# A change to a kernel

A Trainium2 kernel in raw Bass. Each change is traced through the code before it is run; then its result is given, and at the end why.

## The inputs

From the reference program:

~~~python
kernel_name = 'mk_vit_tower_d1_tok_img768_r4_8bcfc3'
~~~

The reference program's inputs, by name, type and shape:

~~~text
x: float32 [64, 3, 224, 224]
L0_tok_W: float32 [768, 192]
L0_tok_b: float32 [192]
L0_tok_pos_table: float32 [197, 192]
L0_tok_class_token: float32 [1, 1, 192]
L0_attn_w_qkv: float32 [576, 192]
L0_attn_b_qkv: float32 [576]
L0_attn_w_proj: float32 [192, 192]
L0_attn_b_proj: float32 [192]
L0_ffn_w1: float32 [192, 96]
L0_ffn_b1: float32 [96]
L0_ffn_w2: float32 [96, 8]
L0_ffn_b2: float32 [8]
L0_ffn_down_w: float32 [8, 192, 256]
L0_ffn_down_b: float32 [8, 256]
L0_ffn_up_w: float32 [8, 256, 192]
L0_ffn_gamma: float32 [192]
L0_ffn_beta: float32 [192]
~~~

## The kernel

This version passes the check below. Parts that the changes do not touch are left out, as marked.

~~~python
from contextlib import ExitStack
import numpy as np
import concourse.bass as bass
from concourse import mybir
F32 = mybir.dt.float32
BF16 = mybir.dt.bfloat16
F16 = mybir.dt.float16
I32 = mybir.dt.int32
U32 = mybir.dt.uint32
ALU = mybir.AluOpType
ACT = mybir.ActivationFunctionType
AXL = mybir.AxisListType
RMAX = bass.bass_isa.ReduceOp.max
B, C_IMG, HW, PATCH = 64, 3, 224, 16
D = 192
SIDE = HW // PATCH
SEQ = SIDE * SIDE + 1
TOK = B * SEQ
HEADS, HD = 12, 16
SLOT = 32
GRP = 3
# ... lines 22 to 28 stand in the diff
LN_EPS = 1e-5
TOPK_EPS = 1e-8
MAGIC = 12582912.0
D1 = D - 128
KB = D1 + 3
SPAD = 256
PCOL = 200
BLK = 512
NBLK = TOK // BLK
TAIL = TOK % 128
ZW = D + 4
TROWS = 256
REGION = (NBLK + 1) * BLK + TROWS
ZROWS = EXP * REGION + TROWS
YROWS = (NBLK + 1) * BLK
NTILES = 108
NOWHERE = 1 << 24
R = 6
LAG = 2
WSCALE = 64.0
COUPLES = B // 2
UNITS = 10
TILES = 37
ROUND = 2 * UNITS
LAST_UNIT = UNITS - 1
LASTS = 36
LAST_AT = 34
STAMP = 69
ORDER_MAX = (0, 1, 2, 6, 9, 7, 3, 8, 4, 5)
ORDER_OUT = (0, 1, 2, 3, 6, 7, 8, 9, 4, 5)
PARTS = 3 * LASTS
VP = 2 * HEADS * SLOT
VW = 2 * VP + 2 * D
def need(eng, sem, value):
    if isinstance(value, int) and value <= 0:
        return
    eng.wait_ge(sem, value)
def need_apart(eng, sem, value, tick):
    need(eng, sem, value)
    if not isinstance(value, int):
        eng.sem_inc(tick, 1)
def repeat(eng, n, body, first=1):
    for i in range(first):
        body(i, False)
    with eng.Fori(first, n - 1) as i:
        body(i, False)
    body(n - 1, True)
def size(u):
    return 4 if u < 8 else u - 6
def at(u):
    return 4 * u if u < 9 else 34
def tiles_before(order, v):
    return sum(size(order[x % UNITS]) for x in range(v))
def lasts_before(order, v):
    return sum(order[x % UNITS] == LAST_UNIT for x in range(v))
def earlier(i, v, slots):
    back = [x for x in range(v - 1, v - 1 - ROUND, -1) if (x % ROUND) % slots == v % slots][0]
    return (i, back) if back >= 0 else (i - 1, back + ROUND)
def columns(flat, u):
    if u < 6:
        g, x = u // 2, u % 2
        return flat[:, 12 * x:12 * x + 12].rearrange("p (b y) -> p b y", y=6)[:, :, 2 * g:2 * g + 2]
    if u < 8:
        return flat[:, 24 + 6 * (u - 6):30 + 6 * (u - 6)].rearrange("p (b y) -> p b y", y=3)[:, :, 0:2]
    return flat[:, 24 + 6 * (u - 8):30 + 6 * (u - 8)].rearrange("p (b y) -> p b y", y=3)[:, :, 2]
def places(u):
    if u < 6:
        return [(k, 12 * (u % 2) + 6 * (k // 2) + 2 * (u // 2) + k % 2) for k in range(4)]
    if u < 8:
        return [(k, 24 + 6 * (u - 6) + 3 * (k // 2) + k % 2) for k in range(4)]
    if u == 8:
        return [(0, 26), (2, 29)]
    return [(0, LASTS), (1, 32), (2, 35)]
def stamped(tile, s, m):
    v = tile[:, s, m].rearrange("p (g x) -> p g x", x=STAMP)[:, :, 0:60]
    return v.rearrange("p g (a y) -> p g a y", y=15)[:, :, :, 0:5]
def ends(tile, s, m):
    v = tile[:, s].rearrange("p g (m t) -> p g m t", m=2)[:, :, m, 192:SEQ]
    return v.rearrange("p g (o t) -> p g o t", o=1).broadcast_to([128, GRP, 4, 5])
def rows_mask(mask):
    return mask[:].rearrange("p (o a q) -> p o a q", o=1, q=1).broadcast_to([128, GRP, 4, 5])
def whole(h, m):
    g, a = h // 4, h % 4
    return 4 * (2 * g + a // 2) + 2 * (a % 2) + m
def rest(h):
    g, a = h // 4, h % 4
    return 24 + 2 * a + g if g < 2 else 32 + a + a // 2
def quantise_inverse(dve, link, out_scale, out_inverse, maximum):
    link(dve.tensor_scalar(out_scale, maximum, 1.0 / QMAX, FLOOR, ALU.mult, ALU.max))
    link(dve.reciprocal(out_inverse, out_scale))
def turn_maxima(nc, p, bank, values, n, sem):
    nc.tensor.transpose(bank[0:n, 0:128], values, p.idf[:]).then_inc(sem, 1)
def spread_maxima(nc, p, bank, n, sem):
    nc.tensor.matmul(bank[:, 128:128 + n], p.ones3[0:n, :], p.diag[0:n, 0:n], start=True, stop=True).then_inc(sem, 1)
def reduce_maxima(dve, p, bank, n, link, row):
    link(dve.tensor_reduce(p.col(row, 0, n), bank[0:n, 0:128], op=ALU.max, axis=AXL.X))
    link(dve.tensor_scalar(p.diag[0:n, 0:n], p.idf[0:n, 0:n], p.col(row, 0, n), None, ALU.mult))
def make_link(eng, sem, start=0):
    count = [start]
    def link(ins):
        count[0] += 1
        ins.then_inc(sem, 1)
        eng.wait_ge(sem, count[0])
    return link
class Program:
    def __init__(self, nc, ctx, ins, out):
        self.nc, self.ins, self.out = nc, ins, out
        self.ctx = ctx
        self.early, self.earlier = ExitStack(), []
        f = F32
        sb = self.sb
        self.hD = nc.dram_tensor("h_rows", (B, SEQ, D), F32, kind="Internal").ap()
        self.h2D = nc.dram_tensor("h2_rows", (B, SEQ, D), F32, kind="Internal").ap()
        self.qD = nc.dram_tensor("q_ints", (COUPLES, 128, 2 * GRP, SEQ), BF16, kind="Internal").ap()
        self.kD = nc.dram_tensor("k_ints", (COUPLES, 128, 2 * GRP, SEQ), BF16, kind="Internal").ap()
        self.vD = nc.dram_tensor("v_ints", (COUPLES, 128, VW), BF16, kind="Internal").ap()
        self.idf = sb("ident_f32", [128, 128], f)
        self.idb = sb("ident_bf16", [128, 128], BF16)
        self.sc = sb("scalars", [128, 48], f)
        self.wp0 = sb("w_proj_q0", [128, D], BF16)
        self.wp1 = sb("w_proj_q1", [KB, D], BF16)
        self.base = sb("list_base", [128, EXP], F32)
        self.ones3 = sb("ones_f32", [3, 128], f)
        self.diag = sb("maxima_diagonal", [3, 3], f)
        self.zs = nc.dram_tensor("listed_rows", (ZROWS, ZW), F32, kind="Internal").ap()
        self.yD = nc.dram_tensor("expert_sums", (2 * YROWS, D), F32, kind="Internal").ap()
    def sb(self, name, shape, dt, ctx=None):
        return (ctx or self.ctx).enter_context(self.nc.sbuf_tensor(name, shape, dt))
    def ps(self, name, shape, dt, ctx):
        return ctx.enter_context(self.nc.psum_tensor(name, shape, dt))
    def sems(self, ctx, prefix, names):
        sems = [ctx.enter_context(self.nc.semaphore(f"{prefix}_{n}")) for n in names.split()]
        if ctx is self.early:
            self.earlier += sems
        return sems
    def far(self, ctx, name, shape, dt):
        return ctx.enter_context(self.nc.sbuf_tensor(name, shape, dt, side="right"))
    def col(self, n, p0=0, p1=128):
        return self.sc[p0:p1, n:n + 1]
(C_ZMAX, C_WMAX, C_PMAX, C_SX, C_SW, C_SP, C_IX, C_IW, C_IP, C_SXW, C_QM, C_KM, C_VM, C_SQ, C_SK, C_SV,
 C_IQ, C_IK, C_IV, C_CQ, C_CK, C_CV, C_ALPHA, C_NALPHA, C_LMIN, C_SA, C_LNSA, C_IALPHA, C_SAV, C_OM, C_SO,
# ... lines 170 to 182 stand in the diff
        p.early, "a", "w_in pos_in id_s pos_s mm_done h_ready st_done ag_done mv_done h_out cls_out cls_st w_max tick_v")
    x_in = p.sems(p.early, "a", " ".join(f"x_in{k}" for k in range(SLOTS)))
    p.id_s, p.mm_done, p.ag_done, p.pos_s = id_s, mm_done, ag_done, pos_s
    PAIRED = B // 2
    ROUNDS = PAIRED // SLOTS
    by_half = lambda v: v.rearrange("p (a n) -> p a n", a=2)
    h4 = p.h[:].rearrange("p (a n) d -> p a n d", a=2)
    mv4 = p.mv[:].rearrange("p (a n) d -> p a n d", a=2)
# ... lines 191 to 199 stand in the diff
        def body(i, last):
            for s in range(SLOTS):
                n = SLOTS * i + s
                sp.wait_ge(mm_done, 2 * n + 2)
                if not last:
                    load(sp, i + 1, s, 0)
                sp.wait_ge(h_ready, 2 * n + 2)
                for a in range(2):
                    sp.dma_start(p.hD[bass.ds(n + a * PAIRED, 1), 1:, :].rearrange("o (h p) d -> p (o h) d", p=HALF),
                                 p.h[:, bass.ds(2 * (n + a * PAIRED), 2), :]).then_inc(h_out, 16)
        repeat(sp, ROUNDS, body)
# ... lines 211 to 217 stand in the diff
        act.dma_start(bias[:], I["L0_tok_b"].rearrange("(o d) -> o d", o=1).broadcast_to([HALF, D])).then_inc(pos_in, 16)
        act.dma_start(p.cls[:], I["L0_tok_class_token"].rearrange("a b d -> (a b) d").broadcast_to([128, D])).then_inc(pos_in, 16)
        act.dma_start(crow[:], pos[0:1, :].broadcast_to([128, D])).then_inc(pos_in, 16)
        for s in range(1, SLOTS):
            load(act, 0, s, 1)
        w = I["L0_attn_w_qkv"]
        act.dma_start(p.w_rows[:, 0:4, :], w[0:512, :].rearrange("(t o) c -> o t c", o=128)).then_inc(p.qkv_in, 16)
        act.dma_start(p.w_rows[0:64, 4, :], w[512:576, :]).then_inc(p.qkv_in, 16)
        act.dma_start(p.w_tail[:, 0, :], I["L0_attn_w_proj"][0:128, :]).then_inc(p.qkv_in, 16)
        act.dma_start(p.w_tail[0:64, 1, :], I["L0_attn_w_proj"][128:192, :]).then_inc(p.qkv_in, 16)
        act.dma_start(p.b_rows[D1:KB], I["L0_attn_b_qkv"].rearrange("(o d) -> o d", o=1).broadcast_to([3, 3 * D])).then_inc(p.qkv_in, 16)
        act.wait_ge(pos_s, 2)
        act.dma_start(p.hD[:, 0, :], p.cls[0:B, :]).then_inc(cls_out, 16)
        def body(i, last):
            for s in range(SLOTS):
                if not last:
                    act.wait_ge(mm_done, 2 * (SLOTS * i + s) + 2)
                    load(act, i + 1, s, 1)
        repeat(act, ROUNDS, body)
        act.wait_ge(cls_out, 16)
    def gpsimd(pool):
        pool.memset(p.idf[:], 0.0).then_inc(id_s, 1)
        pool.wait_ge(id_s, 1)
        pool.affine_select(out=p.idf[:], in_=p.idf[:], compare_op=ALU.not_equal, fill=1.0, base=0,
                           pattern=[[-1, 128]], channel_multiplier=1).then_inc(id_s, 1)
        pool.wait_ge(id_s, 2)
        pool.tensor_copy(p.idb[:], p.idf[:]).then_inc(id_s, 1)
        pool.memset(p.ones3[:], 1.0).then_inc(id_s, 1)
        pool.iota(p.base[:], pattern=[[REGION, EXP]], base=0, channel_multiplier=0,
                  allow_small_or_imprecise_dtypes=True).then_inc(id_s, 1)
    def tensor(pe):
        pe.wait_ge(id_s, 5)
# ... lines 250 to 273 stand in the diff
        link(dve.memset(p.sc[:], 0.0))
        link(dve.memset(p.col(C_EPS), LN_EPS))
        link(dve.memset(p.mx[:], 0.0))
        dve.wait_ge(pos_in, 64)
        dve.tensor_tensor(posb[:], posb[:], bias[:].rearrange("p (o d) -> p o d", o=1).broadcast_to([HALF, 2, D]), ALU.add).then_inc(pos_s, 1)
        dve.tensor_tensor(p.cls[:], p.cls[:], crow[:], ALU.add).then_inc(pos_s, 1)
        dve.wait_ge(pos_s, 2)
        cst = p.cst
        link(dve.bn_stats(cst[:, 0:6], p.cls[:]))
        link(dve.bn_aggr(cst[:, 6:8], cst[:, 0:6]))
        link(dve.tensor_reduce(cst[:, 8:9], p.cls[:], op=ALU.max, axis=AXL.X))
        link(dve.tensor_reduce(cst[:, 9:10], p.cls[:], op=ALU.min, axis=AXL.X))
        def weight_maxima():
            pm, w_rows, w_tail = p.pm, p.w_rows, p.w_tail
            dve.wait_ge(p.qkv_in, 80)
            link(dve.tensor_reduce(pm[:, 1:2], w_rows[:, 0:4, :], op=ALU.max, axis=AXL.XY, apply_absolute_value=True))
            link(dve.tensor_reduce(cst[0:64, 12:13], w_rows[0:64, 4, :], op=ALU.max, axis=AXL.X, apply_absolute_value=True))
            link(dve.tensor_tensor(pm[0:64, 1:2], pm[0:64, 1:2], cst[0:64, 12:13], ALU.max))
            link(dve.tensor_reduce(pm[:, 2:3], w_tail[:, 0, :], op=ALU.max, axis=AXL.X, apply_absolute_value=True))
            link(dve.tensor_reduce(cst[0:64, 13:14], w_tail[0:64, 1, :], op=ALU.max, axis=AXL.X, apply_absolute_value=True))
            link(dve.tensor_tensor(pm[0:64, 2:3], pm[0:64, 2:3], cst[0:64, 13:14], ALU.max))
            dve.sem_inc(w_max, 1)
        def weight_integers():
            dve.wait_ge(p.red, 2)
            link(dve.tensor_scalar(p.sc[:, C_SW:C_SW + 2], bank[:, 128:130], 1.0 / QMAX, FLOOR, ALU.mult, ALU.max))
            link(dve.reciprocal(p.sc[:, C_IW:C_IW + 2], p.sc[:, C_SW:C_SW + 2]))
            for v, rows, k in ((p.w_rows[:, 0:4], 128, C_IW), (p.w_rows[0:64, 4:5], 64, C_IW),
                               (p.w_tail[:, 0:1], 128, C_IP), (p.w_tail[0:64, 1:2], 64, C_IP)):
                link(dve.tensor_scalar(v, v, p.col(k, 0, rows), MAGIC, ALU.mult, ALU.add))
                link(dve.tensor_scalar(v, v, MAGIC, None, ALU.subtract))
            dve.sem_inc(p.w_ok, 1)
        def body(i, last):
            for s in range(SLOTS):
                n = SLOTS * i + s
                for h in range(2):
                    t = 2 * n + h
                    at = bass.ds(t, 1)
                    row = h4[:, :, at, :].rearrange("p a o d -> p a (o d)")
                    dve.wait_ge(mm_done, t + 1)
                    dve.tensor_tensor(row, mm[h][0:HALF, :, 0:D], posb[:, h:h + 1, :].broadcast_to([HALF, 2, D]),
                                      ALU.add).then_inc(h_ready, 1)
                    dve.wait_ge(h_ready, t + 1)
                    need(dve, ag_done, t - 1)
                    top = by_half(p.hmax[:])[:, :, at].rearrange("p a o -> p (a o)")
                    low = by_half(p.hmin[:])[:, :, at].rearrange("p a o -> p (a o)")
                    dve.tensor_reduce(top, row, op=ALU.max, axis=AXL.X)
                    for a in range(2):
                        ins = dve.bn_stats(st6[:, h, a, :], row[:, a])
                    ins.then_inc(st_done, 1)
                    dve.tensor_reduce(low, row, op=ALU.min, axis=AXL.X)
                    need(dve, mv_done, t - 1)
                    need_apart(dve, st_done, t + 1, tick_v)
                    for a in range(2):
                        ins = dve.bn_aggr(mv[:, h, a, :], st6[:, h, a, :])
# ... lines 328 to 341 stand in the diff
def normalise(p, c):
    nc, I = p.nc, p.ins
    NT = 2 * B
    rstd = p.sb("rstd", [HALF, NT], F32, c)
    t0 = p.sb("row_tmp0", [HALF, NT], F32, c)
    t1 = p.sb("row_tmp1", [HALF, NT], F32, c)
    cw0 = p.sb("w_qkv0", [128, 3 * D], BF16, c)
    bpart = p.sb("bias_parts", [KB, 4, 3 * D], BF16, c)
    y = p.sb("y", [HALF, 2, 2, D], F32, c)
    cy = p.sb("class_y", [128, D], F32, c)
    cst, pm, mx = p.cst, p.pm, p.mx
    pa = [p.ps(f"pa{k}", [128, 512], F32, c) for k in range(2)]
    pq = p.ps("pq", [128, 5, 512], F32, c)
    bank = p.ps("maxima", [128, 512], F32, c)
    (chain, chain_a, w_t, w_out, ones_ok, b_ok, bch, y_ready, t_done, x_ready, cls_t, cls_turned,
     q_done, q_max, red2, eps_ok, max_ok, rows_ok, tick_t) = p.sems(
        p.early, "b", "chain chain_a w_t w_out ones_ok b_ok bch y_ready t_done x_ready cls_t cls_turned "
        "q_done q_max red2 eps_ok max_ok rows_ok tick_t")
    PAIRS = PB // 2
    DOUBLES = ([((q, j), (q, j + 1)) for q in range(PAIRS) for j in (0, 2)]
               + [((q, 4), (q + 1, 4)) for q in range(0, PAIRS, 2)])
    ND = len(DOUBLES)
    CUTS = [ND * w // PB for w in range(PB + 1)]
    def chunk(j):
        return min(128, 3 * D - j * 128)
    x0, x1 = p.x0, p.x1
    cw1 = p.cw1
    def gpsimd(pool):
        def ones(g):
            pool.memset(x1[D1:KB, g * PB:(g + 1) * PB, :], 1.0).then_inc(ones_ok, 1)
        pool.wait_ge(p.mm_done, B)
        ones(0)
        pool.wait_ge(ones_ok, 1)
        link = make_link(pool, bch)
        rows = slice(D1, KB)
        x = p.b_rows[rows]
        pool.wait_ge(rows_ok, 1)
        link(pool.tensor_scalar(x, x, p.col(C_IX, D1, KB), p.col(C_IW, D1, KB), ALU.mult, ALU.mult))
        for j in range(3):
            link(pool.tensor_copy(bpart[rows, j], x))
            if j < 2:
                link(pool.tensor_tensor(x, x, bpart[rows, j], ALU.subtract))
        for j in range(3):
            link(pool.tensor_scalar(bpart[rows, j], bpart[rows, j], p.idf[rows, D1 + j:D1 + j + 1], None, ALU.mult))
        link(pool.tensor_tensor(bpart[rows, 3], bpart[rows, 0], bpart[rows, 1], ALU.add))
        link(pool.tensor_tensor(cw1[rows], bpart[rows, 3], bpart[rows, 2], ALU.add))
        pool.sem_inc(b_ok, 1)
        for g in range(1, NG):
            ones(g)
        pool.wait_ge(ones_ok, NG)
        pool.wait_ge(w_out, 6)
        for to, w in ((p.wslot0, cw0), (p.wslot1, cw1)):
            for t in range(2):
                link(pool.tensor_copy(to[:].rearrange("p g a w -> p (g a) w")[:, :, HD * t:HD * t + HD],
                                      w[:, t * D:(t + 1) * D].rearrange("p (s d) -> p s d", d=HD)))
        link(pool.tensor_copy(p.wv0[:], cw0[:, 2 * D:3 * D]))
    def scalar(act):
        act.wait_ge(eps_ok, 1)
        act.activation(t1[:], p.mv[:, :, 1], ACT.Sqrt, bias=p.col(C_EPS, 0, HALF)).then_inc(chain_a, 1)
        act.activation(cst[:, 10:11], cst[:, 7:8], ACT.Sqrt, bias=p.col(C_EPS)).then_inc(chain_a, 1)
        act.wait_ge(w_t, 1)
        act.copy(cw0[:, 0:512], pq[:, 2, :]).then_inc(w_out, 1)
        act.copy(cw1[0:D1, 0:512], pq[0:D1, 3, :]).then_inc(w_out, 1)
        act.copy(cw0[:, 512:3 * D], pq[:, 4, 0:64]).then_inc(w_out, 1)
        act.copy(cw1[0:D1, 512:3 * D], pq[0:D1, 4, 64:128]).then_inc(w_out, 1)
        act.copy(p.wp0[:], pq[:, 4, 128:128 + D]).then_inc(w_out, 1)
        act.copy(p.wp1[0:D1], pq[0:D1, 4, 128 + D:512]).then_inc(w_out, 1)
        act.wait_ge(rows_ok, 1)
        def normal(i, s, w2):
            t = PB * (2 * i + s) + w2
            b = w2 % 2
            need(act, t_done, t - 1)
            for u in range(2):
                at = 2 * t + u
                ins = act.activation(y[:, b, u, :], p.h[:, bass.ds(at, 1), :].rearrange("p o d -> p (o d)"),
                                     ACT.Identity, scale=rstd[:, bass.ds(at, 1)], bias=t0[:, bass.ds(at, 1)])
            ins.then_inc(y_ready, 1)
        normal(0, 0, 0)
        def body(i, last):
            for s in range(2):
# ... lines 422 to 429 left out
    def tensor(pe):
# ... lines 431 to 444 left out
        turn_maxima(nc, p, bank, pm[:, 0:1], 1, p.red)
        pe.wait_ge(max_ok, 2)
        spread_maxima(nc, p, bank, 1, p.red)
# ... lines 448 to 450 left out
        def turn(i, s, w2):
# ... lines 452 to 455 left out
            for u in range(2):
                cols = slice(u * HALF, (u + 1) * HALF)
                nc.tensor.transpose(pa[b][:, cols], y[:, b, u, 0:128], p.idf[0:HALF, 0:HALF])
                cols = slice(256 + u * HALF, 256 + (u + 1) * HALF)
                done = nc.tensor.transpose(pa[b][0:D1, cols], y[:, b, u, 128:D], p.idf[0:HALF, 0:HALF])
# ... lines 461 to 474 left out
        def body(i, last):
            for s in range(2):
                for w2 in range(PB):
# ... lines 478 to 483 left out
                    if isinstance(i, int) and i == 0 and s == 1 and w2 == 0:
                        pe.wait_ge(w_out, 6)
                        pe.wait_ge(b_ok, 1)
                    if s or not (isinstance(i, int) and i == 0):
# ... lines 488 to 493 left out
        turn_maxima(nc, p, bank, pm[:], 3, red2)
        pe.wait_ge(max_ok, 4)
        spread_maxima(nc, p, bank, 3, red2)
    def vector(dve):
        link = make_link(dve, chain)
        dve.sem_inc(eps_ok, 1)
# ... lines 500 to 510 left out
        link(dve.tensor_tensor(pm[:, 0:1], cst[:, 8:9], cst[:, 10:11], ALU.mult))
        link(dve.tensor_reduce(cst[0:HALF, 11:12], t0[:], op=ALU.max, axis=AXL.X))
        link(dve.tensor_tensor(pm[0:HALF, 0:1], pm[0:HALF, 0:1], cst[0:HALF, 11:12], ALU.max))
        dve.sem_inc(max_ok, 1)
        dve.wait_ge(p.red, 3)
        reduce_maxima(dve, p, bank, 1, link, C_TOP)
        dve.sem_inc(max_ok, 1)
        dve.wait_ge(p.red, 4)
        link(dve.tensor_scalar(p.col(C_SX), bank[:, 128:129], 1.0 / QMAX, FLOOR, ALU.mult, ALU.max))
        link(dve.reciprocal(p.col(C_IX), p.col(C_SX)))
        link(dve.tensor_scalar(rstd[:], rstd[:], p.col(C_IX, 0, HALF), None, ALU.mult))
        link(dve.scalar_tensor_tensor(out=t0[:], in0=mean, scalar=-1.0, in1=rstd[:], op0=ALU.mult, op1=ALU.mult))
        dve.sem_inc(rows_ok, 1)
# ... lines 524 to 526 left out
        dve.sem_inc(cls_t, 1)
# ... lines 528 to 531 left out
        def spread(i, s, w2):
# ... lines 533 to 535 left out
            for dst, src, rows in ((x0, pa[b][:, 0:2 * HALF], 128), (x1, pa[b][0:D1, 256:256 + 2 * HALF], D1)):
                to = dst[0:rows, bass.ds(t, 1), 1:SEQ].rearrange("p o x -> p (o x)")
                ins = dve.tensor_scalar(to, src, MAGIC, MAGIC, ALU.add, ALU.subtract)
            ins.then_inc(x_ready, 1)
        def maxima(g, d):
            dve.wait_ge(q_done, ND * g + d + 1)
            (q, j), _ = DOUBLES[d]
            to = mx[0:chunk(j), bass.ds(g, 1), j:j + 2, q] if j < 4 else mx[0:chunk(j), bass.ds(g, 1), j, q:q + 2]
            dve.tensor_reduce(to.rearrange("p o k -> p (o k)"), pq[0:chunk(j), 2 * (d % 2):2 * (d % 2) + 2, 0:2 * SEQ],
                              op=ALU.max, axis=AXL.X, apply_absolute_value=True).then_inc(q_max, 1)
        def body(i, last):
            for s in range(2):
                for w2 in range(PB):
                    spread(i, s, w2)
                    if s or not (isinstance(i, int) and i == 0):
# ... lines 551 to 557 left out
        link(dve.tensor_copy(pm[:, 0:1], cst[:, 0:1]))
        link(dve.tensor_tensor(pm[0:64, 0:1], pm[0:64, 0:1], cst[0:64, 1:2], ALU.max))
        link(dve.tensor_copy(pm[:, 1:2], cst[:, 2:3]))
        link(dve.tensor_tensor(pm[64:128, 1:2], pm[64:128, 1:2], cst[64:128, 1:2], ALU.max))
        link(dve.tensor_tensor(pm[:, 2:3], cst[:, 3:4], cst[:, 4:5], ALU.max))
        dve.sem_inc(max_ok, 1)
        dve.wait_ge(red2, 1)
        reduce_maxima(dve, p, bank, 3, link, C_TOP)
        dve.sem_inc(max_ok, 1)
        dve.wait_ge(red2, 2)
        s3 = p.sc[:, C_SQ:C_SQ + 3]
        link(dve.tensor_scalar(s3, bank[:, 128:131], p.col(C_SXW), 1.0 / QMAX, ALU.mult, ALU.mult))
# ... lines 570 to 583 left out
def attend_maxima(p):
    nc = p.nc
    with ExitStack() as c:
# ... lines 587 to 608 left out
        with nc.Block() as block:
# ... lines 610 to 631 left out
            def _(pool):
# ... lines 633 to 645 left out
                def copies(n, s):
                    need_apart(pool, qk_done, 6 * (n - 1), tick_p)
                    for x, xl, rows in ((p.x0, xl0, 128), (p.x1, xl1, KB)):
                        v = x[:, bass.ds(2 * n, 2), :]
                        to = xl[:, s].rearrange("p (k m t) -> p k m t", k=2, m=2)
                        pool.tensor_copy(to[:, 0], v[:, :, 128:192]).then_inc(x_ready, 1)
                        pool.tensor_copy(to[:, 1, :, 0:60].rearrange("p m (o t) -> p m o t", t=5),
# ... lines 653 to 666 left out
                def values_second(n, s):
                    need_apart(pool, y_ready, 6 * n + 5, tick_p)
                    for m in range(2):
                        half = slice(64 * m, 64 * m + 64)
                        need_apart(pool, used, 7 * n + 4 + m, tick_p)
                        for a in range(2):
                            src = y[half, 0, 0:D].rearrange("p (j w) -> p j w", w=2 * HD)[:, :, HD * a:HD * a + HD]
                            to = vs[half, s, VP + m * VP // 2:VP + (m + 1) * VP // 2]
                            dst = to.rearrange("p (j w) -> p j w", w=2 * SLOT)[:, :, 48 * a:48 * a + HD]
# ... lines 676 to 807 left out
            def _(act):
                alpha = act.alloc_register("alpha")
                act.reg_load(alpha, p.sc[0:1, C_ALPHA:C_ALPHA + 1].bitcast(I32))
                def body(i, last):
                    for s in range(2):
                        n = 2 * i + s
                        for w in range(UNITS):
# ... lines 815 to 818 left out
                            for k, to in places(u):
                                act.activation(gone[:, v % 2, k], ps[v % 3][:, k, 0:SEQ], ACT.Exp, scale=alpha,
                                               bias=nb[:, s, to:to + 1],
                                               accum_out=p.lsum[:, bass.ds(n * TILES + to, 1)]).then_inc(exp_done, 1)
# ... lines 823 to 863 left out
def attend(p):
# ... lines 865 to 867 left out
    with ExitStack() as c0:
# ... lines 869 to 874 left out
        def place_second(sp, a, m, lo, hi, sem):
            to = p.qD[lo:hi, SLOT * a + HD:SLOT * a + HD + 3, :, 128:192].rearrange("n k (g m) t -> m (k g) n t", m=2)[m]
            sp.dma_start(to, turned[72 + 9 * a:81 + 9 * a, lo:hi, 64 * m:64 * m + 64]).then_inc(sem, 16)
        def place_last(sp, a, k, m, j, sem):
            lo, hi = spans[j]
            to = p.qD[lo:hi, SLOT * a + HD + k, :, 192:SEQ].rearrange("n (g m) t -> m n g t", m=2)[m]
            rows = last_rows[j][k * (hi - lo):(k + 1) * (hi - lo), 64 * m + 15 * a:64 * m + 15 * a + 15]
            sp.dma_start(to, rows.rearrange("n (g t) -> n g t", t=5)).then_inc(sem, 16)
        with ExitStack() as c:
# ... lines 884 to 889 left out
            bank = p.ps("smallest", [128, 512], F32, c)
            chain, low, red, lnd, split, turn, out_a, out_v = p.sems(p.ctx, "d", "chain low red lnd split turn out_a out_v")
# ... lines 892 to 894 left out
            with nc.Block() as block:
# ... lines 896 to 924 left out
                def _(pe):
                    pe.wait_ge(low, 1)
                    turn_maxima(nc, p, bank, p.col(C_TMP), 1, red)
                    pe.wait_ge(low, 2)
                    spread_maxima(nc, p, bank, 1, red)
# ... lines 930 to 935 left out
                def _(dve):
# ... lines 937 to 939 left out
                    dve.sem_inc(low, 1)
                    link(dve.reciprocal(p.col(C_IALPHA), p.col(C_NALPHA)))
                    dve.wait_ge(red, 1)
                    reduce_maxima(dve, p, bank, 1, link, C_TOP)
                    dve.sem_inc(low, 1)
                    for j, (lo, hi) in enumerate(spans):
# ... lines 946 to 962 left out
                        dve.sem_inc(split, 1)
                        if j == 0:
# ... lines 965 to 967 left out
                            dve.wait_ge(red, 2)
                            link(dve.tensor_scalar(p.col(C_TMP), bank[:, 128:129], -1.0, None, ALU.mult))
                            link(dve.reciprocal(p.col(C_MIN), p.col(C_TMP)))
                            link(dve.tensor_scalar(p.col(C_SA), p.col(C_MIN), 1.0 / QMAX, FLOOR, ALU.mult, ALU.max))
                            dve.sem_inc(low, 1)
# ... lines 973 to 983 left out
        with ExitStack() as c:
# ... lines 985 to 995 left out
            (init_v, init_p, l_ready, s_ready, e_ready, p_dve, p_pool, o_done, o_out, o_abs, chain, red, placed, apart, tick_v,
             tick_p) = p.sems(
                p.ctx, "e", "init_v init_p l_ready s_ready e_ready p_dve p_pool o_done o_out o_abs chain red placed apart tick_v "
# ... lines 999 to 1003 left out
            def rounded(eng, i, v):
                pool_first = sum(x % UNITS in ON_POOL for x in range(v))
                if v % UNITS in ON_POOL:
                    need(eng, p_pool, 2 * len(ON_POOL) * i + pool_first + 1)
                else:
                    need(eng, p_dve, 2 * (UNITS - len(ON_POOL)) * i + v - pool_first + 1)
            def rounding(eng, sem, tick, i, s, w):
                n, v, u = 2 * i + s, UNITS * s + w, ORDER_OUT[w]
                need_apart(eng, o_done, 12 * (n - 1), tick)
                need_apart(eng, e_ready, ROUND * i + v + 1, tick)
                eng.tensor_scalar(pr[:, s, at(u):at(u) + size(u), 0:SEQ], ex[:, v % 4, 0:size(u)], 1.0, 128.0,
                                  ALU.mult, ALU.add).then_inc(sem, 1)
            with nc.Block() as block:
# ... lines 1017 to 1083 left out
                def _(pe):
# ... lines 1085 to 1143 left out
                    def body(i, last):
                        for s in range(2):
                            n = 2 * i + s
                            pe.wait_ge(qk_in[s], 32 * i + 32)
                            for w in range(UNITS):
                                scores(i, s, w)
                                if w == 3 and not (isinstance(n, int) and n == 0):
                                    ready(1 - s, i - 1 + s)
                                    products_low(n - 1, 1 - s, 0)
                                if w == 5 and not (isinstance(n, int) and n == 0):
                                    products_low(n - 1, 1 - s, 1)
                                if w == 8 and not (isinstance(n, int) and n == 0):
# ... lines 1156 to 1162 left out
                    turn_maxima(nc, p, pb, p.col(C_TMP), 1, red)
                    pe.wait_ge(chain, 4)
                    spread_maxima(nc, p, pb, 1, red)
# ... lines 1166 to 1181 left out
                def _(dve):
# ... lines 1183 to 1188 left out
                    def outputs(n, t):
                        dve.wait_ge(o_done, 12 * n + (8 if t < 2 else 12))
                        src, o = (pa[:, t], p.o0) if t < 2 else (pb[:], p.o1)
                        first = (2 * n + t % 2) * SEQ
                        less = src[:, SEQ:SEQ + 1]
                        dve.tensor_scalar(o[:, bass.ds(first, SEQ)], src[:, 0:SEQ], less, None, ALU.subtract).then_inc(o_out, 1)
# ... lines 1195 to 1201 left out
                    def body(i, last):
                        for s in range(2):
                            n = 2 * i + s
                            for w in range(UNITS):
                                if w not in ON_POOL:
                                    rounding(dve, p_dve, tick_v, i, s, w)
                                if w in (5, 7, 9) and not (isinstance(n, int) and n == 0):
                                    outputs(n - 1, (5, 7, 9).index(w))
                                if w == 1 and not (isinstance(n, int) and n < 2):
# ... lines 1211 to 1220 left out
                    dve.wait_ge(red, 1)
                    reduce_maxima(dve, p, pb, 1, link, C_TOP)
                    dve.wait_ge(red, 2)
# ... lines 1224 to 1229 left out
def blocks(eng, body, slots=2):
# ... lines 1231 to 1234 left out
    with eng.Fori(1, NBLK // slots) as i:
        round_(i)
    body(NBLK, 0, NBLK // slots, 3)
def is_block(n, values):
    return isinstance(n, int) and n in values
# ... lines 1240 to 1243 left out
def load_rows(eng, sem, buf, s, src, n, nt):
    if nt == 4:
        eng.dma_start(buf[:, s], src[bass.ds(n * BLK, BLK), :].rearrange("(t p) d -> p t d", p=128)).then_inc(sem, 16)
    else:
        eng.dma_start(buf[:, s, 0:2], src[n * BLK:n * BLK + 256, :].rearrange("(t p) d -> p t d", p=128)).then_inc(sem, 16)
        eng.dma_start(buf[0:TAIL, s, 2], src[n * BLK + 256:n * BLK + 256 + TAIL, :]).then_inc(sem, 16)
def store_rows(eng, sem, dst, n, buf, s, nt):
    if nt == 4:
        eng.dma_start(dst[bass.ds(n * BLK, BLK), :].rearrange("(t p) d -> p t d", p=128), buf[:, s]).then_inc(sem, 16)
    else:
        eng.dma_start(dst[n * BLK:n * BLK + 256, :].rearrange("(t p) d -> p t d", p=128), buf[:, s, 0:2]).then_inc(sem, 16)
        eng.dma_start(dst[n * BLK + 256:n * BLK + 256 + TAIL, :], buf[0:TAIL, s, 2]).then_inc(sem, 16)
def landed(i, nt):
    return 16 * i + 16 if nt == 4 else 16 * i + 32
def chain_from(eng, sem, base):
    count = [0]
    def link(ins):
        count[0] += 1
        ins.then_inc(sem, 1)
        eng.wait_ge(sem, base + count[0])
# ... lines 1264 to 1266 left out
def project(p, c):
    nc, I = p.nc, p.ins
# ... lines 1269 to 1316 left out
    def sync(sp):
        def weights(n):
            if is_block(n, [1]):
                sp.dma_start(p.dw0[:], I["L0_ffn_down_w"][:, 0:128, :].rearrange("e c h -> c e h")).then_inc(wts, 16)
            if is_block(n, [2]):
                for half in range(2):
                    sp.dma_start(p.dw1[half * D1:(half + 1) * D1],
                                 I["L0_ffn_down_w"][:, 128:D, :].rearrange("e c h -> c e h")).then_inc(wts, 16)
            if is_block(n, [3]):
                sp.dma_start(p.uw[:], I["L0_ffn_up_w"].rearrange("e (m h) d -> h (e m) d", h=128)).then_inc(wts, 16)
                with nc.allow_non_contiguous_dma("2048 words of bias, once"):
                    sp.dma_start(p.db[:].rearrange("p (x o) -> p x o", o=1),
                                 I["L0_ffn_down_b"].rearrange("e (m h o) -> h (e m) o", h=128, o=1)).then_inc(wts, 16)
# ... lines 1330 to 1359 left out
    def scalar(act):
# ... lines 1361 to 1366 left out
        def body(n, s, i, nt):
# ... lines 1368 to 1379 left out
            for t, rows in tiles(nt):
                at = bass.ds(4 * n + t, 1)
                ins = act.activation(za[0:rows, s, t, 0:D], h2[0:rows, s % 2, t], ACT.Identity, scale=p.rstd2[0:rows, at],
                                     bias=p.nmr2[0:rows, at])
# ... lines 1384 to 1396 left out
    def tensor(pe):
# ... lines 1398 to 1432 left out
        def body(n, s, i, nt):
            first = isinstance(n, int) and n == 0
            if not first:
# ... lines 1436 to 1438 left out
            if not first:
# ... lines 1440 to 1453 left out
    def vector(dve):
# ... lines 1455 to 1517 left out
        link = make_link(dve, bch)
# ... lines 1519 to 1521 left out
        rows = slice(D1, KB)
# ... lines 1523 to 1528 left out
        link(dve.scalar_tensor_tensor(out=bpart[rows, 3], in0=bpart[rows, 1], scalar=p.idf[rows, D1 + 1:D1 + 2],
                                      in1=bpart[rows, 3], op0=ALU.mult, op1=ALU.add))
        link(dve.scalar_tensor_tensor(out=p.wp1[rows], in0=bpart[rows, 2], scalar=p.idf[rows, D1 + 2:D1 + 3],
                                      in1=bpart[rows, 3], op0=ALU.mult, op1=ALU.add))
# ... lines 1533 to 1537 left out
        def body(n, s, i, nt):
# ... lines 1539 to 1560 left out
            at = bass.ds(4 * n, nt)
            dve.reciprocal(p.rstd2[:, at], dev[:, b, 0:nt]).then_inc(rcp, 1)
            dve.wait_ge(rcp, n + 1)
            dve.wait_ge(ags, n + 1)
            dve.scalar_tensor_tensor(out=p.nmr2[:, at], in0=mv[:, 0:nt, 0], scalar=-1.0, in1=p.rstd2[:, at],
# ... lines 1566 to 1578 left out
def plan(p, c, far):
# ... lines 1580 to 1611 left out
    def sync(sp):
        sp.wait_ge(init, 3)
        def pad(first):
            sp.dma_start(p.zs[first, :].rearrange("(q t) d -> q t d", t=2), p.pad[:]).then_inc(p.padded, 16)
        pad(slice(EXP * REGION, EXP * REGION + TROWS))
        sp.wait_ge(starts, 1)
        for k in range(EXP):
            first = sp.value_load(pidu[0:1, k:k + 1], min_val=0, max_val=ZROWS - TROWS)
            pad(bass.ds(first, TROWS))
# ... lines 1621 to 1629 left out
    def vector(dve):
        link = make_link(dve, chain)
# ... lines 1632 to 1636 left out
        dve.sem_inc(starts, 1)
# ... lines 1638 to 1658 left out
        for k in range(1, LAG + R):
            at = lead[:, k:k + NTILES - R + 1:R]
            link(dve.scalar_tensor_tensor(out=code[:], in0=at, scalar=float(EXP ** k), in1=code[:], op0=ALU.mult, op1=ALU.add))
        link(dve.tensor_copy(p.texp[:], code[:]))
        dve.sem_inc(p.tabled, 1)
# ... lines 1664 to 1678 left out
    def gates_vector(dve):
        link = make_link(dve, gchain)
        link(dve.tensor_tensor(p.lg[:].rearrange("p (n t) e -> p n t e", t=4), p.lg[:].rearrange("p (n t) e -> p n t e", t=4),
                               lab[:, :, 0, :].rearrange("p n (t o) -> p n t o", o=1).broadcast_to([128, NBLK + 1, 4, EXP]), ALU.subtract))
        dve.sem_inc(go, 1)
        link(dve.tensor_tensor(pb[:], lab[:, :, 1, :], lab[:, :, 0, :], ALU.subtract))
        dve.sem_inc(go, 1)
# ... lines 1686 to 1697 left out
def experts_of(eng, p, i, k0=0):
    v = eng.value_load(p.texp[0:1, bass.ds(i, 1)], min_val=0, max_val=EXP ** (LAG + R) - 1)
    return {k: (v // EXP ** (k + LAG)) % EXP for k in range(k0, R)}
def experts(p, c, far):
    nc = p.nc
    T = TROWS // 128
# ... lines 1704 to 1706 left out
    to = p.far(far, "row_places", [128, R, T], I32)
# ... lines 1708 to 1742 left out
    def gpsimd(pool):
        def places(i, k):
            need_apart(pool, z_in[k], 16 * i + 16, tick_p)
            need_apart(pool, sent[k], 16 * T * i, tick_p)
            pool.tensor_copy(to[:, k], zin[:, k, :, D:D + 1].rearrange("p t o -> p (t o)")).then_inc(pl, 1)
        def send(i, k):
# ... lines 1749 to 1751 left out
            for t in range(T):
                pool.indirect_dma_start(p.yD[:, :], bass.IndirectOffsetOnAxis(ap=to[:, k, t:t + 1].bitcast(U32), axis=0),
# ... lines 1754 to 1767 left out
    def tensor(pe):
# ... lines 1769 to 1791 left out
        def back_up(i, k, e):
# ... lines 1793 to 1796 left out
            for t in range(T):
                rows = slice(t * 128, (t + 1) * 128)
                first = True
                for m in range(2):
                    cols = bass.ds(e * 2 * D + m * D, D)
                    for w, v in ((p.uh, gh), (p.uh, gl), (p.ul, gh)):
                        last = nc.tensor.matmul(pu[b][:, t, 0:D], v[:, k % G, m, rows], w[:, cols], start=first,
                                                stop=(m == 1 and w is p.ul))
                        first = False
# ... lines 1806 to 1811 left out
        def body(i, last):
            e = experts_of(pe, p, i, -LAG)
            for k in range(R):
# ... lines 1815 to 1818 left out
                elif not (isinstance(i, int) and i == 0):
# ... lines 1820 to 1824 left out
    def scalar(act):
# ... lines 1826 to 1845 left out
        def body(i, last):
            e = experts_of(act, p, i)
            for k in range(R):
# ... lines 1849 to 1852 left out
                elif not (isinstance(i, int) and i == 0):
# ... lines 1854 to 1882 left out
def finish(p, c):
    nc, I = p.nc, p.ins
# ... lines 1885 to 1902 left out
    (init, w_in, zr, dgs, wsum, rsum, sts, ags, ves, rsd, nms, ns, gb, ys, zd, tick_v, tick_t) = p.sems(
        p.ctx, "i", "init w_in zr dgs wsum rsum sts ags ves rsd nms ns gb ys zd tick_v tick_t")
# ... lines 1905 to 1911 left out
    def sync(sp):
        sp.dma_start(gam[:], I["L0_ffn_gamma"].rearrange("(o d) -> o d", o=1).broadcast_to([128, D])).then_inc(w_in, 16)
        sp.dma_start(bet[:], I["L0_ffn_beta"].rearrange("(o d) -> o d", o=1).broadcast_to([128, D])).then_inc(w_in, 16)
# ... lines 1915 to 1929 left out
    def gpsimd(pool):
        pool.memset(half[:], -0.5).then_inc(init, 1)
        pool.wait_ge(init, 1)
        pool.wait_ge(w_in, 32)
# ... lines 1934 to 1964 left out
    def scalar(act):
# ... lines 1966 to 1974 left out
        def body(n, s, i, nt):
            act.wait_ge(h_in[s], landed(i, nt))
            need(act, rsum, n - 3)
            for t, rows in tiles(nt):
                at = bass.ds(4 * n + t, 1)
                ins = act.activation(z[0:rows, s, t], h2[0:rows, s, t], ACT.Identity, scale=p.rstd2[0:rows, at],
                                     bias=p.nmr2[0:rows, at])
# ... lines 1982 to 1994 left out
    def vector(dve):
        dve.wait_ge(w_in, 32)
# ... lines 1997 to 2040 left out
def build(nc, ins, out):
    with ExitStack() as ctx:
        p = Program(nc, ctx, ins, out)
        with ExitStack() as c:
            p.h = p.sb("h_rows_all", [HALF, 2 * B, D], F32, c)
            p.hmax = p.sb("h_max", [HALF, 2 * B], F32, c)
            p.hmin = p.sb("h_min", [HALF, 2 * B], F32, c)
            p.mv = p.sb("h_mean_var", [HALF, 2 * B, 2], F32, c)
# ... lines 2049 to 2052 left out
            p.pm = p.sb("partition_max", [128, 3], F32, c)
            p.cst = p.sb("class_stats", [128, 16], F32, c)
            p.mx = p.sb("qkv_max", [128, NG, 5, PB // 2], F32, c)
            p.qkv_in, p.w_ok, p.red = p.sems(p.early, "a", "qkv_in w_ok red")
# ... lines 2057 to 2117 left out
    p.counted, p.cleared, p.tabled, p.padded, p.hi, p.lo = p.sems(p.ctx, "l", "counted cleared tabled padded hi lo")
# ... lines 2119 to 2169 left out
_INS = ["x", "L0_tok_W", "L0_tok_b", "L0_tok_pos_table", "L0_tok_class_token", "L0_attn_w_qkv", "L0_attn_b_qkv",
# ... lines 2171 to 2185 left out
~~~

## The check

Each version is built for the chip and then run in the instruction-level simulator with its race detector on. The run must end, and the outputs must be finite and agree with the reference within bounds. A version can fail by a data race, a semaphore race, a deadlock, NaN or inf, wrong values, a read of memory that it has not written, or a refusal by the build. The simulator fills memory that was never written with NaN and refuses most reads of bytes that still belong to an earlier tile.

## Change 1, to the kernel above

~~~diff
--- before.py
+++ after.py
@@ -22,7 +22,7 @@
 PB = 8
 NG = B // PB
 HALF = (SEQ - 1) // 2
-SLOTS = 4
+SLOTS = 2
 EXP, HID, GATE = 8, 256, 96
 QMAX = 127.0
 FLOOR = 1e-8
@@ -170,13 +170,13 @@
  C_IO, C_CO, C_SOUT, C_TMP, C_MQ, C_CQK, C_MIN, C_EPS, C_ISOUT, C_ONES, C_TOP) = range(42)
 def embed(p, c):
     nc, I = p.nc, p.ins
-    w_tok = p.sb("w_tok", [128, PATCH, D], F32, c)
+    w_tok = p.sb("w_tok", [96, PATCH // 2, D], F32, c)
     posb = p.sb("posb", [HALF, 2, D], F32, c)
     bias = p.sb("tok_bias", [HALF, D], F32, c)
     st6 = p.sb("bn6", [HALF, 2, 2, 6], F32, c)
     mv = p.sb("mean_var", [HALF, 2, 2, 2], F32, c)
     crow = p.sb("class_row2", [128, D], F32, c)
-    xs = p.sb("x_rows", [128, SLOTS, HW * SIDE], F32, c)
+    xs = p.sb("x_rows", [96, SLOTS, 2, HW * SIDE], F32, c)
     mm = [p.ps(f"mm{k}", [128, 2, 512], F32, c) for k in range(2)]
     bank = p.ps("weight_maxima", [128, 512], F32, c)
     (w_in, pos_in, id_s, pos_s, mm_done, h_ready, st_done, ag_done, mv_done, h_out, cls_out, cls_st, w_max, tick_v) = p.sems(
@@ -191,9 +191,11 @@
     def load(eng, i, s, a):
         b = SLOTS * i + s + a * PAIRED
         for ch in range(C_IMG):
-            rows = I["x"][bass.ds(b, 1), ch].rearrange("o (hp r) w -> (o r) hp w", r=PATCH)
-            at = 64 * a + PATCH * ch
-            eng.dma_start(xs[at:at + PATCH, s, :].rearrange("p (hp w) -> p hp w", w=HW), rows).then_inc(x_in[s], 16)
+            for k in range(2):
+                rows = I["x"][bass.ds(b, 1), ch, :, 8 * k:].rearrange("o (hp r) w -> (o r) hp w", r=PATCH)
+                at = 48 * k + PATCH * ch
+                to = xs[at:at + PATCH, s, a, :].rearrange("p (hp w) -> p hp w", w=HW)
+                eng.dma_start(to[:, :, 0:HW - 8 * k], rows).then_inc(x_in[s], 16)
     def sync(sp):
         for s in range(SLOTS):
             load(sp, 0, s, 0)
@@ -211,7 +213,8 @@
         sp.wait_ge(h_out, 16 * B)
     def scalar(act):
         for a in range(2):
-            act.dma_start(w_tok[64 * a:64 * a + 48], I["L0_tok_W"].rearrange("(q w) d -> q w d", w=PATCH)).then_inc(w_in, 16)
+            act.dma_start(w_tok[48 * a:48 * a + 48],
+                          I["L0_tok_W"].rearrange("(q w) d -> q w d", w=PATCH)[:, 8 * a:8 * a + 8, :]).then_inc(w_in, 16)
         load(act, 0, 0, 1)
         pos = I["L0_tok_pos_table"]
         act.dma_start(posb[:], pos[1:, :].rearrange("(h p) d -> p h d", p=HALF)).then_inc(pos_in, 16)
@@ -250,24 +253,23 @@
         pe.wait_ge(w_in, 32)
         def body(i, last):
             for s in range(SLOTS):
-                pe.wait_ge(x_in[s], 96 * i + 96)
+                pe.wait_ge(x_in[s], 192 * i + 192)
                 for h in range(2):
                     t = 2 * (SLOTS * i + s) + h
                     need(pe, h_ready, t - 1)
-                    for w in range(PATCH):
-                        for a in range(2):
-                            lo = 64 * a
+                    for a in range(2):
+                        for w in range(PATCH // 2):
                             first = HALF * PATCH * h + w
                             last_ins = nc.tensor.matmul(mm[h][0:HALF, a, 0:D],
-                                                        xs[lo:lo + 48, s, first:first + (HALF - 1) * PATCH + 1:PATCH],
-                                                        w_tok[lo:lo + 48, w, :], start=(w == 0), stop=(w == PATCH - 1))
+                                                        xs[:, s, a, first:first + (HALF - 1) * PATCH + 1:PATCH],
+                                                        w_tok[:, w, :], start=(w == 0), stop=(w == PATCH // 2 - 1))
                     last_ins.then_inc(mm_done, 1)
-                if isinstance(i, int) and i == 0 and s == 1:
-                    pe.wait_ge(w_max, 1)
-                    turn_maxima(nc, p, bank, p.pm[:, 1:3], 2, p.red)
-                if isinstance(i, int) and i == 0 and s == 2:
-                    pe.wait_ge(w_max, 2)
-                    spread_maxima(nc, p, bank, 2, p.red)
+                    if last and (s, h) == (1, 0):
+                        pe.wait_ge(w_max, 1)
+                        turn_maxima(nc, p, bank, p.pm[:, 1:3], 2, p.red)
+                    if last and (s, h) == (1, 1):
+                        pe.wait_ge(w_max, 2)
+                        spread_maxima(nc, p, bank, 2, p.red)
         repeat(pe, ROUNDS, body)
     def vector(dve):
         link = make_link(dve, cls_st)
@@ -328,14 +330,14 @@
                     ins.then_inc(ag_done, 1)
                     dve.wait_ge(ag_done, t + 1)
                     dve.tensor_copy(mv4[:, :, at, :].rearrange("p a o d -> p a (o d)"), mv[:, h]).then_inc(mv_done, 1)
-                if isinstance(i, int) and i == 0 and s == 0:
-                    weight_maxima()
-                if isinstance(i, int) and i == 0 and s == 1:
-                    dve.wait_ge(p.red, 1)
-                    reduce_maxima(dve, p, bank, 2, link, C_TOP)
-                    dve.sem_inc(w_max, 1)
-                if isinstance(i, int) and i == 0 and s == 2:
-                    weight_integers()
+                    if last and (s, h) == (0, 1):
+                        weight_maxima()
+                    if last and (s, h) == (1, 0):
+                        dve.wait_ge(p.red, 1)
+                        reduce_maxima(dve, p, bank, 2, link, C_TOP)
+                        dve.sem_inc(w_max, 1)
+                    if last and (s, h) == (1, 1):
+                        weight_integers()
         repeat(dve, ROUNDS, body)
         dve.wait_ge(mv_done, 2 * PAIRED)
     return sync, gpsimd, tensor, scalar, vector
~~~

### Trace

1. Hunks in order.
 - SLOTS goes from 4 to 2, which changes ROUNDS, the number of `x_in` semaphores and the slot dimension.
 - `w_tok` becomes [96, 8, 192] and `xs` becomes [96, 2, 2, 3136].
 - `load` issues six DMAs per call, and k picks partitions 48k and a column shift of 8k.
 - The two `w_tok` loads each take half of the w range.
 - The PE waits for 192 per round, contracts over 96 partitions, and puts a outside w. The turn and spread of the maxima move to the last round, inside the h loop.
 - The DVE moves `weight_maxima`, `reduce_maxima` and `weight_integers` to the last round too.

2. Round structure. PAIRED = 32, so ROUNDS = 16. `repeat` emits body(0, False), a Fori over 1..14, and body(15, True). n runs from 0 to 31 and t from 0 to 63. A load for round i+1 is issued at i = 0..14 and reaches b = 2·15+1+32 = 63, the last image. No index goes past the end.

3. Do the source and destination shapes agree? For k=0 the source is (1, 224, 224), rearranged to (16, 14, 224), and the destination is `to[:, :, 0:224]`. For k=1 the source is `8:`, 216 columns, giving (16, 14, 216), and the destination is `to[:, :, 0:216]`. They agree. Partitions are 48k+16ch .. +16, at most 96. The last dimension is contiguous on both sides and partitions come from dim 0 only.

4. Columns 216..223 of each 224-wide row in partitions 48..95 are never written. Are they read? The matmul reads flat 1568h + w + 16j, with w in 0..7 and j in 0..97. Since 224 = 14·16, the position inside a row is 16·wp + w, at most 208+7 = 215. For h=1, w=7, the last element is 1568+7+1552 = 3127, which is row 13, column 215. The step of 16 never lands on 216..223, so the hole stays unread. The slice end 3128 is within 3136.

5. Does the contraction pair pixels with the right weights? Partition 48k+16ch+r, element w, holds x[ch, 16hp+r, 16wp+w+8k]. `w_tok[48 * a:48 * a + 48]` holds W rows with q = 16ch+r and inner index w+8a. Both halves use the same shift, so 8 matmuls of 96 rows sum the same 768 products as 16 of 48. The index a of `xs` is now the image half, and `mm[h][0:HALF, a, 0:D]` still receives image n+32a.

6. Operand legality: both operands start at partition 0 with 96 partitions, the output has 98 partitions and 192 fp32 columns, inside one 2 KiB bank. `mm[h]` is [2, 512] fp32, so a=0 and a=1 lie in different banks. The flags `start=(w == 0)` and `stop=(w == PATCH // 2 - 1)` open one group per bank at a time, and the groups now run one after the other. No group clears another's bits.

7. `x_in[s]`: SP gives 6·16 = 96 and ACT gives 96 per round, 192 in all. Trips: i=0 waits 192, i=7 waits 1536, i=15 waits 3072. Could a later load fill an earlier count? Loads for i+1 follow `wait_ge(mm_done, 2n+2)` on both queues, and that count needs the matmuls which stand behind the PE's wait. Only the full total meets each wait. The `w_tok` loads still give 32.

8. Overwrite of `xs`: round i+1 writes slot s once mm_done reaches 2n+2, meaning both h of that n. `last_ins` is now a=1, w=7; the tensor engine page of the Trainium skill says matmuls complete in program order, so the increment covers the a=0 reads as well. For `mm[h]`, `need(pe, h_ready, t - 1)` means the add of t-2 has finished before it is overwritten.

9. Last-round handshake, by hand. The DVE after t=61, at (0,1), runs `weight_maxima` (needs qkv_in 80, five DMAs issued early by ACT) and brings w_max to 1. The PE at t=62 needs h_ready 61, runs its matmuls and brings mm_done to 63, then waits w_max 1, turns, and red becomes 1. The DVE at t=62 waits mm_done 63, available before the turn, then waits red 1, reduces, and w_max becomes 2. The PE at t=63 needs h_ready 62, which came from t=61. It gives mm_done 64, waits w_max 2, spreads, and red becomes 2. The DVE at t=63 needs mm_done 64, then red 2. Is there a cycle? Each wait points to something issued earlier on the other engine, so none closes.

10. Are the new conditions inside the right loop? Both sets stand within `for h`, where s, h and `last` are Python values; `last` is False inside the Fori, so each piece is emitted exactly once. The `link` counts on `cls_st` continue from the prelude with the same total, and nothing in the loop alters them.

11. Data of the maxima: `pm[:, 1:3]` is written through `link`, which waits for each completion, before `sem_inc(w_max, 1)`. The PE's turn writes `bank[0:2, 0:128]`, the DVE reads it after red 1, and `diag` is written and waited for before w_max 2. The spread writes columns 128:130 only after the DVE's read of the bank is complete. The two engines never overlap on that bank.

12. What follows in `normalise`, now that `w_ok` comes at the very end? Its PSUM may reuse embed's banks, so could the PE write over `bank` while `weight_integers` reads it? The weight transposes need integer weights, which exist only after `w_ok`, itself after that read. The PE's lines around this wait are left out. `p.red` reaches 3 and 4 there, after 2, in the same order on both engines. ACT's first write there, `t1`, waits `eps_ok`, which the DVE raises after all of embed. `cst` columns 12 and 13 are scratch; 7, 8 and 10 are not touched.

13. Pool's `ones(0)` waits `p.mm_done` ≥ B = 64. The total is 32·2 = 64, reached only after the last read of `xs`. The new layout shifts buffers: `xs` keeps 50176 bytes per partition and `w_tok` drops from 12288 to 6144. Could `x1` now fall on `posb`, which the DVE still reads for t=63? The allocation lines of `x1` are left out, so this stays a residual doubt. The small buffers take only 3200 bytes ahead of a 50176-byte `xs`. Space shrinks, so no shortage arises.

14. `weight_integers` later: readers of C_SW and C_IW in `normalise` come after `rows_ok`, which the DVE gives after this work. `h_out` still totals 64·16 = 1024, matching `16 * B`. `st_done`, `ag_done` and `mv_done` waits go by t and are independent of SLOTS.

15. Weighing: no printed line yields a fault. The riskiest new access is the strided read of partitions 48..95 beside the unwritten columns; it is closed by `first = HALF * PATCH * h + w` with w below 8, which ends at column 215. The next risk, the late handshake, closes through w_max and red. What remains is the unseen overlay of buffers and the unseen waits in `normalise`. The forecast is that the version passes.

Verdict before the run: it passes the check (chance of passing: 88 in 100).

### Result

The version passed the check.

## Why change 1 passed

A near version deadlocked:

~~~text
DeadlockException: Deadlock detected!
simulate(): machine quiescent with 65 timeline(s) still parked — deadlock:
  core 0 I-1516: parked on SemWait { wait: SyncWait { sync_type: semaphore, id: 121, ant_name: Some("b_w_t"), wait_mode: sem_ge_imm, wait_value: Some(1), wait_reg: None }, receive_overhead_ns: 8 }
  core 0 I-2526: parked on SemWait { wait: SyncWait { sync_type: semaphore, id: 102, ant_name: Some("a_red"), wait_mode: sem_ge_imm, wait_value: Some(3), wait_reg: None }, receive_overhead_ns: 7 }
[cut]
~~~

From that version to this one:

~~~diff
--- before.py
+++ after.py
@@ -265,10 +265,10 @@
                                                         w_tok[:, w, :], start=(w == 0), stop=(w == PATCH // 2 - 1))
                     last_ins.then_inc(mm_done, 1)
-                if isinstance(i, int) and i == 0 and s == 1:
-                    pe.wait_ge(w_max, 1)
-                    turn_maxima(nc, p, bank, p.pm[:, 1:3], 2, p.red)
-                if isinstance(i, int) and i == 0 and s == 2:
-                    pe.wait_ge(w_max, 2)
-                    spread_maxima(nc, p, bank, 2, p.red)
+                    if last and (s, h) == (1, 0):
+                        pe.wait_ge(w_max, 1)
+                        turn_maxima(nc, p, bank, p.pm[:, 1:3], 2, p.red)
+                    if last and (s, h) == (1, 1):
+                        pe.wait_ge(w_max, 2)
+                        spread_maxima(nc, p, bank, 2, p.red)
         repeat(pe, ROUNDS, body)
     def vector(dve):
@@ -331,12 +331,12 @@
                     dve.wait_ge(ag_done, t + 1)
                     dve.tensor_copy(mv4[:, :, at, :].rearrange("p a o d -> p a (o d)"), mv[:, h]).then_inc(mv_done, 1)
-                if isinstance(i, int) and i == 0 and s == 0:
-                    weight_maxima()
-                if isinstance(i, int) and i == 0 and s == 1:
-                    dve.wait_ge(p.red, 1)
-                    reduce_maxima(dve, p, bank, 2, link, C_TOP)
-                    dve.sem_inc(w_max, 1)
-                if isinstance(i, int) and i == 0 and s == 2:
-                    weight_integers()
+                    if last and (s, h) == (0, 1):
+                        weight_maxima()
+                    if last and (s, h) == (1, 0):
+                        dve.wait_ge(p.red, 1)
+                        reduce_maxima(dve, p, bank, 2, link, C_TOP)
+                        dve.sem_inc(w_max, 1)
+                    if last and (s, h) == (1, 1):
+                        weight_integers()
         repeat(dve, ROUNDS, body)
         dve.wait_ge(mv_done, 2 * PAIRED)
~~~

The easiest break was `SLOTS = 2`. The removed lines emitted `spread_maxima` on the PE and `weight_integers()` on the DVE only under `s == 2`, while `for s in range(SLOTS)` now gives s = 0 and 1.

The near version keeps those conditions, so neither call is emitted. `a_red` then gets 1 from the embed turn, and `dve.sem_inc(p.w_ok, 1)` is missing. The message shows two parked waits: `b_w_t` at 1, the value of `act.wait_ge(w_t, 1)`, and `a_red` at 3, the value of `dve.wait_ge(p.red, 3)`. The likely chain is that the PE waits in `normalise` for `w_ok` before transposing the weights. `w_t` and the next turn then never come. That PE wait is left out of the print. Even if the PE had run on, one turn would have brought `red` only to 2 at that point.

This version emits them under `if last and (s, h) == (1, 1)`. `repeat` calls `body(n - 1, True)` once, so both calls appear once. By code, `red` is 2 after embed, and the two increments in `normalise` meet 3 and 4. The late handshake is acyclic: the PE's `last_ins.then_inc(mm_done, 1)` precedes each `w_max` wait, so the DVE can reach its part. The rule comes from the code and the message: a wait needs an emitted increment.

On a chip. No chip run of this version is shown, and a pass in the simulator leaves that open.

The trace in hindsight. The forecast was right. Step 10 decided it, by finding that each moved piece is emitted exactly once; step 9 showed that the waits form no cycle. Neither said that the old `s == 2` pieces would vanish with two slots, which is what the near version shows.

Steps 12 and 13 rested on left-out lines: the PE's wait for `w_ok`, and where `x1` is placed. The run settles both for this build in the simulator. It also settles the unwritten columns of step 4, since a read of them by these matmuls would have failed the check.

To carry over. When a change lowers the count of a Python-unrolled loop, list every one-off block guarded by a literal index of that loop, confirm that the index still occurs, and count the semaphore increments those blocks supply to later waits.
